# A change to a kernel

A Trainium2 kernel in Tile. Each change is traced through the code before it is run; then its result is given, and at the end why.

## The inputs

The reference program's inputs, by name, type and shape:

~~~text
x: float32 [384, 1024]
src: int32 [6528]
dst: int32 [6528]
edge_type_5: int32 [6528]
L0_gnn_edge_type_weights: float32 [4]
L0_gnn_wq: float32 [1024, 1024]
L0_gnn_bq: float32 [1024]
L0_gnn_wk: float32 [1024, 1024]
L0_gnn_bk: float32 [1024]
L0_gnn_wv: float32 [1024, 1024]
L0_gnn_bv: float32 [1024]
L0_gnn_wiq: float32 [1024, 1024]
L0_gnn_biq: float32 [1024]
L0_gnn_wik: float32 [1024, 1024]
L0_gnn_bik: float32 [1024]
L0_gnn_wiv: float32 [1024, 1024]
L0_gnn_biv: float32 [1024]
L0_gnn_wo: float32 [1024, 1024]
L0_gnn_bo: float32 [1024]
~~~

## The kernel

This version passes the check below. Parts that the changes do not touch are left out, as marked.

~~~python
from contextlib import ExitStack
import concourse.bass as bass
import concourse.tile as tile
from concourse import mybir
from concourse.masks import make_identity
from concourse._compat import with_exitstack
F32 = mybir.dt.float32
F32R = mybir.dt.float32r
# ... lines 9 to 14 stand in the diff
AX = mybir.AxisListType
N, D, NT, KT, NP = 384, 1024, 3, 8, 8
E = 6528
EC = E // 128
CELLS = N * N
EPS = 1e-5
@with_exitstack
def gnn_kernel(ctx: ExitStack, tc: tile.TileContext, x, edges, erows, etw, wq, wk, wv, wiq, wik, wiv, wo,
               bcol, bo, out):
    nc = tc.nc
    const = ctx.enter_context(tc.tile_pool(name="const", bufs=1))
    big = ctx.enter_context(tc.tile_pool(name="big", bufs=1))
    wpool = ctx.enter_context(tc.tile_pool(name="wpool", bufs=4))
    work = ctx.enter_context(tc.tile_pool(name="work", bufs=2))
    psum = ctx.enter_context(tc.tile_pool(name="psum", bufs=2, space=bass.MemoryType.PSUM))
# ... lines 30 to 52 stand in the diff
    def load(w):
        if w < NCH:
            n, m = chunks[w]
            raw[w] = wpool.tile([128, D], F32, tag="raw", name="raw", bufs=8)
            SP.dma_start(raw[w], W[n][m])
    cols = const.tile([128, 200], F32, name="cols")
    ncol = [0]
    def col(n=1):
# ... lines 61 to 67 stand in the diff
    t_g = {n: col() for n in ("k", "iq", "ik", "o")}
    def wscale(w):
        n = chunks[w][0]
        if n in u_g:
            return u_g[n]
        return u_u[:, unit_of[w]:unit_of[w] + 1]
    def planes_of(w):
        t = wpool.tile([128, 2, D], F16, tag="whl", name="whl", bufs=8)
        whl[w] = t[:, 0, :], t[:, 1, :]
    def hi(w, eng=None, c=slice(0, D)):
        if w < NCH:
            if w not in whl:
                planes_of(w)
            if eng is None:
                ACT.activation(whl[w][0][:, c], raw[w][:, c], AF.Copy, scale=wscale(w))
            else:
                eng.tensor_scalar(whl[w][0][:, c], raw[w][:, c], wscale(w), None, op0=OP.mult)
    def lo(w, eng=None, c=slice(0, D)):
        if w < NCH:
            (eng or DVE).scalar_tensor_tensor(whl[w][1][:, c], raw[w][:, c], wscale(w), whl[w][0][:, c],
# ... lines 88 to 94 stand in the diff
        DVE.tensor_scalar(dst, dst, floor, 2.0 ** -14, op0=OP.max, op1=OP.mult)
# ... lines 96 to 101 stand in the diff
    def bound_scale(i, ps):
        t, u, e = (a[:, i:i + 1] for a in (t_u, u_u, e_u))
# ... lines 104 to 120 stand in the diff
    xn = [xna[:, t * D:(t + 1) * D] for t in range(NT)]
    ert = work.tile([128, N], F32, tag="e", name="er", bufs=EB)
    er = ert[:, :2 * EC].bitcast(I32)
    bc = const.tile([128, 48], F32, name="bc")
    ew = const.tile([128, 4], F32, name="ew")
    ed = const.tile([128, 3 * EC], I32, name="ed")
    ACT.dma_start(ew, etw.partition_broadcast(128))
    for t in range(NT):
        if t == 2:
            load(0)
        SP.dma_start(xt[t], x[t * 128:(t + 1) * 128, :])
    SP.dma_start(er, erows)
    load(1)
    SP.dma_start(ed, edges)
    SP.dma_start(bc, bcol)
    for c in range(2, 7):
        load(c)
    ident = const.tile([128, 128], F32, name="ident")
    make_identity(nc, ident)
    upper = const.tile([128, 128], F32, name="upper")
    epsc, sq, dump, onec = (col() for _ in range(4))
    w8 = col(12)
    ones = onec.bitcast(BF16)[:, 0:1]
    EPSC = 2.0 ** -22
    DVE.memset(epsc, EPS * EPSC)
    ACT.activation(sq, epsc, AF.Exp)
    edge = const.tile([128, 4, EC], F32, name="edge")
# ... lines 148 to 150 left out
    tabs = [dram.tile([CELLS + 128, 1], F32, name=f"tab{g}") for g in range(NTAB)]
    ma = const.tile([128, NT, N], F32, name="ma")
    krow = dram.tile([EC, 128], F32, name="krow")
    zero = work.tile([128, N], F32, tag="e", name="zero", bufs=EB)
    mbt = {}
    def mask_consts():
        POOL.memset(ones, 1.0)
        POOL.memset(upper, 1.0)
        POOL.affine_select(upper, upper, pattern=[[1, 128]], compare_op=OP.is_gt, fill=0.0, base=0,
                           channel_multiplier=-1)
        POOL.iota(dump.bitcast(I32), pattern=[[0, 1]], base=CELLS, channel_multiplier=1)
        POOL.tensor_copy(w8[:, 8:9], dump.bitcast(I32))
        POOL.memset(zero, 0.0)
    def mask_fill():
        POOL.memset(ma, -3.0e38)
        for j in range(NT):
            POOL.tensor_scalar(ma[:, j, j * 128:(j + 1) * 128], ident, 3.0e38, -3.0e38, op0=OP.mult, op1=OP.add)
    def table_clear(g):
        SP.dma_start(tabs[g][:CELLS, :].rearrange("(j p m) o -> p j (m o)", p=128, m=N),
                     zero[:, None, :].to_broadcast([128, NT, N]))
    def mask_keys():
        POOL.tensor_copy(ed.bitcast(F32), ed)
        POOL.tensor_scalar(tmpe[:, 0, :], tmpe[:, 0, :], float(N), None, op0=OP.mult)
        POOL.tensor_tensor(key, tmpe[:, 0, :], tmpe[:, 1, :], OP.add)
    def softplus_a():
        DVE.tensor_scalar(w8[:, 0:4], ew, 0.0, None, op0=OP.max)
        DVE.scalar_tensor_tensor(w8[:, 4:8], ew, -1.0, ew, op0=OP.mult, op1=OP.min)
    def softplus_b():
        ACT.activation(w8[:, 4:8], w8[:, 4:8], AF.Exp)
        ACT.activation(w8[:, 4:8], w8[:, 4:8], AF.Ln, bias=1.0)
        ACT.activation(sq, epsc, AF.Sqrt)
    def softplus_c():
        DVE.tensor_tensor(w8[:, 4:8], w8[:, 4:8], w8[:, 0:4], OP.add)
        DVE.tensor_scalar(w8[:, 4:8], w8[:, 4:8], 8.0, 1.0e-37, op0=OP.mult, op1=OP.max)
    def mask_values():
        t, ty = tmpe[:, 0, :], tmpe[:, 2, :]
        POOL.tensor_scalar(val, ty, 0.0, w8[:, 7:8], op0=OP.is_equal, op1=OP.mult)
        for i in range(4):
            POOL.tensor_scalar(t, ty, float(i + 1), w8[:, 4 + i:5 + i], op0=OP.is_equal, op1=OP.mult)
            POOL.tensor_tensor(val, val, t, OP.add)
    krt = work.tile([128, N], F32, tag="e", name="kr", bufs=EB)
    kf = ert[:, :2 * EC]
    def key_rows():
        POOL.tensor_copy(kf, er)
        POOL.tensor_scalar(kf[:, :EC], kf[:, :EC], float(N), None, op0=OP.mult)
        POOL.tensor_tensor(krt[:, :EC], kf[:, :EC], kf[:, EC:], OP.add)
        SP.dma_start(krow.rearrange("c j -> (c j)").rearrange("(p e) -> p e", p=128), krt[:, :EC])
    rows = {}
    PA = 6
    sc_order = [r * RNG + j for j in range(RNG) for r in range(NTAB)]
    def parts(g):
        return [(r * RNG + g * PA, min(r * RNG + (g + 1) * PA, (r + 1) * RNG)) for r in range(NTAB)]
    krv = {}
    def key_load(g, s):
        if s == 0:
            krv[g] = work.tile([128, 2 * NT * N], F32, tag="pt", name="rows")
        c0, c1 = parts(g)[s]
        dst = krv[g][:, s * PA * 128:(s * PA + c1 - c0) * 128]
        for c in range(c0, c1):
            rows[c] = krv[g][:, (s * PA + c - c0) * 128:(s * PA + c - c0 + 1) * 128]
        SP.dma_start(dst, krow[c0:c1, :].rearrange("c j -> (c j)").partition_broadcast(128))
    def mask_base():
        for j in range(NT):
            d = work.tile([128, N], F32, tag="e", name="d", bufs=EB)
            POOL.tensor_tensor(d[:, :128], ident, w8[:, 7:8].to_broadcast([128, 128]), OP.mult)
# ... lines 216 to 222 stand in the diff
        k, n, i, t0 = (a.rearrange("p (r j) -> p r j", r=NTAB)[:, :, j0:j1] for a in (key, cnt, idx, tmpe[:, 0, :]))
        DVE.scalar_tensor_tensor(t0, n, 2.0 * CELLS, k, op0=OP.mult, op1=OP.add)
        DVE.tensor_scalar(i, t0, w8[:, 8:9], None, op0=OP.min)
    nde, nsc = [0], [0]
    def detects(n):
        for i in range(nde[0], min(EC, nde[0] + n)):
            mask_detect(sc_order[i])
            if i + 1 == NTAB * JI[1]:
                mask_index(JI.pop(0), JI[0])
            nde[0] = i + 1
    def scatters(n):
        for i in range(nsc[0], min(EC, nsc[0] + n)):
            c = sc_order[i]
            POOL.indirect_dma_start(out=tabs[c // RNG],
                                    out_offset=bass.IndirectOffsetOnAxis(ap=idx[:, c:c + 1], axis=0),
                                    in_=val[:, c:c + 1], in_offset=None)
            nsc[0] = i + 1
    def mask_load(g):
        assert nsc[0] == EC
        if g % 2 == 0:
            mbt["t"] = work.tile([128, 2, NT, N], F32, tag="pt", name="mbs")
        mbt[g] = mbt["t"][:, g % 2, :, :]
# ... lines 245 to 251 stand in the diff
        return lnt[:, 24 * t + i:24 * t + i + n]
    def ln_bn(t, h):
        DVE.bn_stats(lnt[:, 80 + 12 * t + 6 * h:86 + 12 * t + 6 * h], xt[t][:, h * 512:(h + 1) * 512])
    def ln_aggr(t):
        DVE.bn_aggr(lcol(t, 0, 2), lnt[:, 80 + 12 * t:92 + 12 * t].rearrange("p (a b) -> p a b", a=2))
        ACT.activation(lcol(t, 2), lcol(t, 1), AF.Sqrt, bias=epsc, scale=EPSC)
        POOL.tensor_scalar(lcol(t, 3), lcol(t, 1), EPSC, EPS * EPSC, op0=OP.mult, op1=OP.add)
    def ln_rstd(t):
        root, vq, inv, rstd = (lcol(t, i) for i in (2, 3, 4, 5))
        DVE.reciprocal(inv, root)
        DVE.scalar_tensor_tensor(root, vq, inv, root, op0=OP.mult, op1=OP.add)
        DVE.reciprocal(rstd, root)
        DVE.tensor_scalar(lcol(t, 6), lcol(t, 0), rstd, -1.0, op0=OP.mult, op1=OP.mult)
    def ln_norm(t, c0, c1, eng):
        src, dst = xt[t][:, c0:c1], xn[t][:, c0:c1]
        if eng is ACT:
            ACT.activation(dst, src, AF.Identity, bias=lcol(t, 6), scale=lcol(t, 5))
        else:
            eng.tensor_scalar(dst, src, lcol(t, 0), lcol(t, 5), op0=OP.subtract, op1=OP.mult)
    def ln_sub(t, c0, c1):
        POOL.tensor_tensor(xn[t][:, c0:c1], xt[t][:, c0:c1], lcol(t, 0).to_broadcast([128, c1 - c0]), OP.subtract)
    def ln_mul(t, c0, c1):
        POOL.tensor_tensor(xn[t][:, c0:c1], xn[t][:, c0:c1], lcol(t, 5).to_broadcast([128, c1 - c0]), OP.mult)
    def ln_turn(t, half):
        ps = lps[t, half] = bank("s" if t < 2 else "g")
        for j in range(4):
# ... lines 278 to 284 stand in the diff
            ACT.activation(hblk(t, half, 0), ps, AF.Relu)
        else:
            eng.tensor_scalar(hblk(t, half, 0), ps, 0.0, None, op0=OP.max)
    def ln_lo(t, half):
        DVE.scalar_tensor_tensor(hblk(t, half, 1), lps[t, half].rearrange("p (k n) -> p k n", k=4), 0.0,
                                 hblk(t, half, 0), op0=OP.max, op1=OP.subtract)
    def warm(n):
        for i in range(n):
            ps = bank("g")
            nc.tensor.transpose(ps[:, :128], ident, ident)
    mask_consts()
    softplus_a()
    softplus_b()
    warm(WARM[0])
    ln_bn(0, 0)
    ln_bn(0, 1)
    ln_aggr(0)
    ln_sub(0, 512, D)
    ln_bn(1, 0)
    ln_rstd(0)
    ln_norm(0, 0, 512, ACT)
    ln_mul(0, 512, D)
    ln_bn(1, 1)
    ln_aggr(1)
# ... lines 309 to 314 left out
    ln_norm(1, 512, D, DVE)
    bound_scale(0, bound_mm(0))
    warm(WARM[1])
    ln_turn(1, 0)
    ln_turn(1, 1)
    ln_hi(0, 0)
    ln_hi(0, 1)
    hi(0, DVE, slice(0, 512))
    hi(0, DVE, slice(512, D))
    ln_bn(2, 0)
    ln_bn(2, 1)
    ln_aggr(2)
    ln_hi(1, 0)
    ln_hi(1, 1)
    lo(0, c=slice(0, 512))
    ln_rstd(2)
    ln_norm(2, 0, 512, ACT)
    ln_norm(2, 512, D, DVE)
    lo(0, c=slice(512, D))
    warm(WARM[2])
    key_rows()
    for s in range(NTAB):
        key_load(0, s)
    mask_keys()
    def mm3(ps, lhi, llo, rhi, rlo, first, last):
        nc.tensor.matmul(ps, lhi, rhi, start=first, stop=False)
        nc.tensor.matmul(ps, lhi, rlo, start=False, stop=False)
# ... lines 342 to 353 stand in the diff
        ln_turn(2, 1)
        ln_hi(2, 0)
        ln_hi(2, 1)
        for t in range(2):
            for h in range(2):
                ln_lo(t, h)
        part(1, 0, 0, 256)
        own_sum(1)
        slot_pe(0, 2)
        part(0, 1, 0, 256)
        part(0, 0, 256, N)
        for h in range(2):
            ln_lo(2, h)
        hi(1)
        lo(1)
        part(1, 0, 256, N)
        slot_pe(0, 5)
        part(0, 1, 256, N)
    vk = home("B")
    vF = vk.rearrange("p (k n) -> p k n", k=KT)
    kT = vk.bitcast(F16).rearrange("p (a k n) -> p a k n", a=2, k=KT)
    vT = home("C", F16, 2 * KT * N).rearrange("p (a k n) -> p a k n", a=2, k=KT)
    qT = home("E", F16, 2 * KT * N).rearrange("p (a k n) -> p a k n", a=2, k=KT)
    fl = {"v": vF}
    pl = {"v": vT, "q": qT}
    BI = {"q": 0, "k": 1, "v": 2, "iq": 3, "ik": 4, "iv": 5}
    amax = {n: col(8) for n in "vqk"}
    top = {n: col() for n in "vqk"}
    t_x, u_x = ({n: col() for n in "vqk"} for _ in range(2))
    B_x, a_x = ({n: col() for n in ("k", "iq", "ik")} for _ in range(2))
    bsum = col(4)
    ksc = col()
    smx8 = col(8)
    ba = {n: col(8) for n in ("k", "iq", "ik")}
    t_A, u_A, t_out, nscale, cc, smx = (col() for _ in range(6))
    sA, bA = col(8), col(8)
    def bias(n):
        return bc[:, BI[n] * 8:BI[n] * 8 + 8]
    def evict(n, m, w, ps):
        if n == "k":
            f = work.tile([128, N], F32, tag="f", name="f", bufs=2)
            h, l = (kT[:, s, m, :] for s in range(2))
            ACT.activation(f, ps[:, :N], AF.Identity, bias=ba[n][:, m:m + 1], scale=2.0 ** -15)
        else:
            f = fl[n][:, m, :]
            ACT.activation(f, ps[:, :N], AF.Identity, bias=bias(n)[:, m:m + 1],
# ... lines 400 to 407 stand in the diff
        DVE.tensor_reduce(top[n], amax[n], axis=AX.X, op=OP.max)
    def x_turn(n):
        ps = bank("s")
        nc.tensor.transpose(ps[:, :128], top[n].to_broadcast([128, 128]), ident)
        return ps
    def x_scale(n, ps):
        DVE.tensor_reduce(top[n], ps[:, :128], axis=AX.X, op=OP.max)
        if n == "k":
            DVE.tensor_scalar(top[n], top[n], t_g[n], 32.0, op0=OP.mult, op1=OP.mult)
        pow2(t_x[n], top[n], 2.0 ** -10)
        DVE.reciprocal(u_x[n], t_x[n])
        if n != "v":
            DVE.tensor_scalar(B_x["i" + n], u_x[n], 2.0 ** -15, None, op0=OP.mult)
        if n == "k":
            DVE.tensor_scalar(ksc, B_x["ik"], t_g[n], 32.0, op0=OP.mult, op1=OP.mult)
    def x_hi(n, k):
        DVE.tensor_scalar(pl[n][:, 0, k, :], fl[n][:, k, :], u_x[n], None, op0=OP.mult)
    def x_lo(n, k):
        DVE.scalar_tensor_tensor(pl[n][:, 1, k, :], fl[n][:, k, :], u_x[n], pl[n][:, 0, k, :],
                                 op0=OP.mult, op1=OP.subtract)
    def bias_sums():
        for i, n in enumerate(("k", "iq", "ik", "iv")):
            ACT.activation(smx8, bias(n), AF.Abs, accum_out=bsum[:, i:i + 1])
    def bias_mm():
        ps = bank("s")
        nc.tensor.matmul(ps[:, 0:4], ones.to_broadcast([128, 128]),
                         bsum.bitcast(BF16).rearrange("p (c two) -> p c two", two=2)[:, :, 1], start=True, stop=True)
# ... lines 435 to 441 stand in the diff
    def g_scale(n, ps):
        DVE.tensor_reduce(smx, ps[:, 0:8], axis=AX.X, op=OP.max)
        if n != "o":
            i = ("k", "iq", "ik").index(n)
            DVE.scalar_tensor_tensor(smx, bsum[:, i:i + 1], B_x[n], smx, op0=OP.mult, op1=OP.add)
        pow2(t_g[n], smx, SMALL if n == "o" else 2.0 ** -10)
        DVE.reciprocal(u_g[n], t_g[n])
        if n != "o":
            DVE.tensor_scalar(a_x[n], u_g[n], B_x[n], None, op0=OP.mult)
            DVE.tensor_scalar(ba[n], bias(n), a_x[n], None, op0=OP.mult)
    def common_scale():
        DVE.tensor_tensor(cc, a_x["iq"], a_x["ik"], OP.mult)
        DVE.reciprocal(nscale, cc)
# ... lines 455 to 461 stand in the diff
        DVE.tensor_scalar(smx, smx, t_x["v"], 2.0 ** 30, op0=OP.mult, op1=OP.mult)
# ... lines 463 to 469 stand in the diff
    def out_scale():
        DVE.tensor_tensor(t_out, t_A, t_g["o"], OP.mult)
    own_at = {0: [2], 1: [3, 4], 2: [5, 6], 3: [7, 8], 4: [9]}
    hi_at = {1: [2], 2: [3], 3: [4, 5], 4: [6], 5: [7]}
# ... lines 474 to 493 stand in the diff
            q.pop(0)()
# ... lines 495 to 509 stand in the diff
    def slot_extra(w):
        if w in X_AT:
            x_top(X_AT[w])
        for n, k in PL_AT.get(w, []):
            x_hi(n, k)
            x_lo(n, k)
        if w == 0:
            mask_values()
        if w == 12:
            ACT.activation(sq, epsc, AF.Exp)
        if w < NTAB:
# ... lines 521 to 546 stand in the diff
            bias_mm()
        if k == 5 and w - 1 in X_AT:
            x_scale(X_AT[w - 1], x_turn(X_AT[w - 1]))
        if (w, k) in G_AT:
# ... lines 551 to 558 stand in the diff
            fl["q"] = home("D").rearrange("p (k n) -> p k n", k=KT)
        for m in range(8):
            slot_head(w)
            slot_extra(w)
            ps = bank("g")
            if w == 0:
# ... lines 565 to 590 stand in the diff
            if t == 1:
                flush(pend)
        w += 2
# ... lines 594 to 600 stand in the diff
        n, p = chunks[w]
        g = n[1]
        f = work.tile([128, N], F32, tag="f", name="f", bufs=2)
# ... lines 604 to 647 stand in the diff
        t, c0, c1 = OT[a]
        hh, ll = (z[:, c0:c1] for z in whl[WO + k])
        mm3(oacc[a][:, :c1 - c0], aoT[:, 0, k, t * 128:(t + 1) * 128], aoT[:, 1, k, t * 128:(t + 1) * 128],
            hh, ll, k == 0, k == KT - 1)
# ... lines 652 to 662 stand in the diff
        while todo:
            a, k = todo[0]
            if now[0] < max(o_step(k), wready[k], J + 1 if a > 2 else 0):
                yield 0
                continue
            todo.pop(0)
            if k == 0:
                oacc[a] = bank("g" if a < 3 else "s")
# ... lines 671 to 677 stand in the diff
            f = work.tile([128, 2 * NT * N], F32, tag="pt", name="pt").bitcast(F16)
            ptv.extend(f[:, j * 6 * N:(j + 1) * 6 * N].rearrange("p (c n) -> p c n", c=6) for j in range(2))
    def do_S(j):
        p, t = divmod(j, 3)
        q, k = qk2["q", p], qk2["k", p]
        sps[j] = [bank("s"), bank("s")]
        for i, (a, b) in enumerate(((0, 0), (0, 1), (1, 0))):
            for o in range(2):
                r = slice(o * 64, o * 64 + 64)
                nc.tensor.matmul(sps[j][o][:, :N], q[r, a, t * 128:(t + 1) * 128], k[r, b, :],
# ... lines 688 to 723 stand in the diff
        for k in range(3):
# ... lines 725 to 737 stand in the diff
        credit[0] += n
        while credit[0] > 0 and gens:
            try:
# ... lines 741 to 784 stand in the diff
        now[0] = 999
        fill(999)
    def finish(a):
        t, c0, c1 = OT[a]
        y = xall[:, t * D + c0:t * D + c1]
        DVE.scalar_tensor_tensor(y, oacc[a][:, :c1 - c0], t_out, y, op0=OP.mult, op1=OP.add)
        SP.dma_start(out[t * 128:(t + 1) * 128, c0:c1], y)
    for a in range(7):
        if a > 2:
            omm(a, 6)
        omm(a, 7)
        finish(a)
def kernel(x, src, dst, edge_type_5, L0_gnn_edge_type_weights, L0_gnn_wq, L0_gnn_bq, L0_gnn_wk, L0_gnn_bk,
           L0_gnn_wv, L0_gnn_bv, L0_gnn_wiq, L0_gnn_biq, L0_gnn_wik, L0_gnn_bik, L0_gnn_wiv, L0_gnn_biv,
           L0_gnn_wo, L0_gnn_bo):
    import numpy as np
    import concourse.bacc as bacc
    from concourse.bass_utils import run_bass_kernel_spmd
    def rows(w):
        return np.ascontiguousarray(np.asarray(w).reshape(8, 128, 8, 128).transpose(0, 3, 2, 1)).reshape(8, 128, 1024)
    def cols(w):
        return np.ascontiguousarray(np.asarray(w).T).reshape(8, 128, 1024)
    def units(w):
        t = np.ascontiguousarray(np.asarray(w).T).reshape(2, 4, 128, 4, 256)
        return np.ascontiguousarray(t.transpose(3, 0, 2, 1, 4)).reshape(8, 128, 1024)
    ins = {
        "x": np.asarray(x),
        "edges": np.ascontiguousarray(np.concatenate(
            [np.asarray(a).reshape(EC, 128).T for a in (src, dst, edge_type_5)], axis=1)),
        "erows": np.ascontiguousarray(np.concatenate([np.asarray(a).reshape(128, EC) for a in (src, dst)], axis=1)),
# ... lines 815 to 817 left out
        "wiv": units(L0_gnn_wiv), "wo": cols(L0_gnn_wo),
# ... lines 819 to 821 left out
        "bo": np.asarray(L0_gnn_bo),
# ... lines 823 to 825 left out
    for name, a in ins.items():
        arrays[f"in_{name}_dram"] = a
        args.append(nc.dram_tensor(f"in_{name}_dram", a.shape, mybir.dt.from_np(a.dtype), kind="ExternalInput").ap())
    args.append(nc.dram_tensor("out_0_dram", (N, D), F32, kind="ExternalOutput").ap())
# ... lines 830 to 833 left out
~~~

## The check

Each version is built for the chip and then run in the instruction-level simulator with its race detector on. The run must end, and the outputs must be finite and agree with the reference within bounds. A version can fail by a data race, a semaphore race, a deadlock, NaN or inf, wrong values, a read of memory that it has not written, or a refusal by the build. The simulator fills memory that was never written with NaN and refuses most reads of bytes that still belong to an earlier tile. Tile gives a tile its slot at its first write; tiles of one tag take their slots in the order in which the code first writes them, while other ready work may be reordered; a deadlock over slots is found when the kernel is built.

## Change 1, to the kernel above

~~~diff
--- before.py
+++ after.py
@@ -9,6 +9,7 @@
 I32 = mybir.dt.int32
 F16 = mybir.dt.float16
 PSC = 32768.0
+LN_PSC = 10.397207708399179
 BF16 = mybir.dt.bfloat16
 AF = mybir.ActivationFunctionType
 OP = mybir.AluOpType
@@ -30,23 +31,30 @@
     dram = ctx.enter_context(tc.tile_pool(name="dram", bufs=1, space=bass.MemoryType.DRAM))
     ctx.enter_context(tc.manual_schedule())
     EB = 6
+    LEAD = 100
     WARM = (20, 6, 0)
     NTAB, RNG = 3, EC // 3
     JI = [0, 1, 3, 5, 8, 11, 14, RNG]
-    DETECTS = (0, 3, 6, 2, 2, 2, 4, 4, 4, 2, 2, 2, 2, 2, 2, 2)
+    DETECTS = (0, 3, 6, 3, 3, 3, 3, 3)
     ACT, DVE, POOL, SP = nc.scalar, nc.vector, nc.gpsimd, nc.sync
     def bank(tag):
         return psum.tile([128, 512], F32, tag=tag, name=tag, bufs={"g": 3, "a": 1, "s": 4}[tag])
     def home(tag, dtype=F32, n=KT * N):
         return big.tile([128, n], dtype, tag=tag, name=tag)
+    IVP = {4: (4, 5), 7: (6, 7)}
     chunks = [(n, m) for n in ("v", "q", "k") for m in range(8)]
-    chunks += [("iv", j) for j in range(8)]
+    chunks += [("iv", j) for j in range(4)]
     for p in range(8):
         chunks += [("iq", p), ("ik", p)]
+        if p in IVP:
+            chunks += [("iv", j) for j in IVP[p]]
     chunks += [("o", k) for k in range(8)]
+    at = {c: i for i, c in enumerate(chunks)}
     NCH = len(chunks)
     W = {"v": wv, "q": wq, "k": wk, "iq": wiq, "ik": wik, "iv": wiv, "o": wo}
-    units = [[0], [1], [2], [3], [4, 5], [6, 7]] + [[c, c + 1] for c in (8, 10, 12, 14, 24, 26, 28, 30)]
+    units = [[0], [1], [2], [3], [4, 5], [6, 7]] + [[c, c + 1] for c in (8, 10, 12, 14)]
+    U0 = len(units)
+    units += [[at["iv", j], at["iv", j + 1]] for j in (0, 2, 4, 6)]
     unit_of = {c: i for i, u in enumerate(units) for c in u}
     WO = NCH - 8
     raw, whl = {}, {}
@@ -61,7 +69,8 @@
         c = ncol[0]
         ncol[0] += n
         return cols[:, c:c + n]
-    l1 = const.tile([128, 64], F32, name="l1")
+    l1 = const.tile([128, 68], F32, name="l1")
+    l1col = {at["iv", j]: 24 + j for j in range(8)}
     l1h = l1.bitcast(BF16).rearrange("p (c two) -> p c two", two=2)[:, :, 1]
     t_u, u_u, e_u, pw = col(18), col(18), col(18), col(4)
     u_g = {n: col() for n in ("k", "iq", "ik", "o")}
@@ -88,7 +97,7 @@
                                               op0=OP.mult, op1=OP.subtract)
     def own_sum(c):
         planes_of(c)
-        ACT.activation(whl[c][1].bitcast(BF16), raw[c], AF.Abs, accum_out=l1[:, c:c + 1])
+        ACT.activation(whl[c][1].bitcast(BF16), raw[c], AF.Abs, accum_out=l1[:, l1col.get(c, c):l1col.get(c, c) + 1])
     SMALL = 2.0 ** -100
     def pow2(dst, src, floor):
         DVE.tensor_scalar(dst.bitcast(I32), src.bitcast(I32), 0x7F800000, None, op0=OP.bitwise_and)
@@ -96,6 +105,7 @@
     def bound_mm(i):
         ps = bank("a" if i < 2 else "s")
         for j, c in enumerate(units[i]):
+            c = l1col.get(c, c)
             nc.tensor.matmul(ps[:, 0:1], ones.to_broadcast([128, 128]), l1h[:, c:c + 1],
                              start=(j == 0), stop=(j == len(units[i]) - 1))
         return ps
@@ -104,17 +114,22 @@
         pow2(t, ps[:, 0:1], SMALL)
         DVE.reciprocal(u, t)
         DVE.tensor_scalar(e, t, 2.0 ** -10, None, op0=OP.mult)
-    scans = [(n, m) for n in ("k", "iq", "ik", "o") for m in range(8)]
-    sbuf = {}
-    def scan_load(i):
-        if 0 <= i < 32:
-            n, m = scans[i]
+    scans = [(n, m, 32 + 8 * i + m) for i, n in enumerate(("k", "iq", "ik")) for m in range(8)]
+    scans += [("iv", m, 24 + m) for m in range(4, 8)] + [("o", m, 56 + m) for m in range(8)]
+    sbuf, nscan = {}, [0, 0]
+    def scan_load(n):
+        for i in range(nscan[0], min(nscan[0] + n, len(scans))):
+            name, m, _ = scans[i]
             sbuf[i] = wpool.tile([128, D], F32, tag="scan", name="scan", bufs=3)
-            SP.dma_start(sbuf[i], W[n][m])
-    def scan_sum(i):
-        if 0 <= i < 32:
-            t = sbuf.pop(i)
-            ACT.activation(t, t, AF.Abs, accum_out=l1[:, 32 + i:33 + i])
+            SP.dma_start(sbuf[i], W[name][m])
+            nscan[0] = i + 1
+    def scan_sum(n):
+        for i in range(nscan[1], min(nscan[1] + n, nscan[0])):
+            t, c = sbuf.pop(i), scans[i][2]
+            ACT.activation(t, t, AF.Abs, accum_out=l1[:, c:c + 1])
+            nscan[1] = i + 1
+    def scan_next():
+        scan_load(nscan[1] + 3 - nscan[0])
     xall = home("F", n=NT * D)
     xt = [xall[:, t * D:(t + 1) * D] for t in range(NT)]
     xna = home("D", n=NT * D)
@@ -216,7 +231,7 @@
             blk = ma[:, j, j * 128:(j + 1) * 128]
             POOL.tensor_tensor(blk, blk, d[:, :128], OP.add)
     def mask_detect(c):
-        jk = work.tile([128, 128], BF16, tag="junk", name="junk", bufs=2)
+        jk = work.tile([128, 128], BF16, tag="junk", name="junk", bufs=1)
         DVE.scalar_tensor_tensor(jk, rows[c], key[:, c:c + 1], upper,
                                  op0=OP.is_equal, op1=OP.mult, accum_out=cnt[:, c:c + 1])
     def mask_index(j0, j1):
@@ -245,7 +260,7 @@
         POOL.dma_start(mbt[g], tabs[g][:CELLS, :].rearrange("(j p m) o -> p j (m o)", p=128, m=N))
     def mask_select(g):
         DVE.copy_predicated(ma, mbt[g].bitcast(I32), mbt[g])
-    hT = home("A", F16, 2 * KT * N).rearrange("p (a k n) -> p a k n", a=2, k=KT)
+    hTs = [home(f"A{i}", F16, KT * N).rearrange("p (a k n) -> p a k n", a=2, k=4) for i in range(2)]
     lnt = work.tile([128, N], F32, tag="e", name="lnt", bufs=EB)
     lps = {}
     def lcol(t, i, n=1):
@@ -278,7 +293,7 @@
             k = half * 4 + j
             nc.tensor.transpose(ps[:, j * 128:(j + 1) * 128], xn[t][:, k * 128:(k + 1) * 128], ident)
     def hblk(t, half, s):
-        return hT[:, s, half * 4:half * 4 + 4, t * 128:(t + 1) * 128]
+        return hTs[half][:, s, :, t * 128:(t + 1) * 128]
     def ln_hi(t, half, eng=ACT):
         ps = lps[t, half].rearrange("p (k n) -> p k n", k=4)
         if eng is ACT:
@@ -342,12 +357,13 @@
         nc.tensor.matmul(ps, llo, rhi, start=False, stop=last)
     def colmm(ps, w, src, k):
         h, l = whl[w]
+        x, c = (src[k // 4], k % 4) if isinstance(src, list) else (src, k)
         mm3(ps[:, :N], h[:, k * 128:(k + 1) * 128], l[:, k * 128:(k + 1) * 128],
-            src[:, 0, k, :], src[:, 1, k, :], k == 0, k == KT - 1)
+            x[:, 0, c, :], x[:, 1, c, :], k == 0, k == KT - 1)
     def first_group(ps):
         def part(a, b, n0, n1):
             for k in range(KT):
-                nc.tensor.matmul(ps[:, n0:n1], whl[0][a][:, k * 128:(k + 1) * 128], hT[:, b, k, n0:n1],
+                nc.tensor.matmul(ps[:, n0:n1], whl[0][a][:, k * 128:(k + 1) * 128], hTs[k // 4][:, b, k % 4, n0:n1],
                                  start=(a == b == k == 0), stop=(a == 0 and b == 1 and k == KT - 1))
         part(0, 0, 0, 256)
         ln_turn(2, 0)
@@ -400,8 +416,8 @@
                            scale=e_u[:, unit_of[w]:unit_of[w] + 1])
         def rest():
             if n == "k":
-                DVE.tensor_copy(h, f)
-                POOL.tensor_tensor(l, f, h, OP.subtract)
+                ACT.activation(h, f, AF.Copy)
+                DVE.tensor_tensor(l, f, h, OP.subtract)
             DVE.tensor_reduce(amax[n][:, m:m + 1], f, axis=AX.X, op=OP.max, apply_absolute_value=True)
         post.append(rest)
     def x_top(n):
@@ -435,7 +451,7 @@
         DVE.tensor_copy(bsum, ps[:, 0:4])
         DVE.memset(B_x["k"], 1.0 / 32)
     def g_mm(n):
-        i = 32 + 8 * ("k", "iq", "ik", "o").index(n)
+        i = {"k": 32, "iq": 40, "ik": 48, "o": 56}[n]
         ps = bank("a" if n == "o" else "s")
         nc.tensor.matmul(ps[:, 0:8], ones.to_broadcast([128, 128]), l1h[:, i:i + 8], start=True, stop=True)
         return ps
@@ -455,7 +471,6 @@
         DVE.tensor_scalar(nscale, nscale, -0.125, None, op0=OP.mult)
     def mask_scale(j):
         DVE.tensor_scalar(ma[:, j, :], ma[:, j, :], cc, -3.0e38, op0=OP.mult, op1=OP.max)
-    U0 = unit_of[24]
     bob = {}
     def ao_scale():
         DVE.tensor_reduce(smx, t_u[:, U0:U0 + 4], axis=AX.X, op=OP.max)
@@ -463,7 +478,7 @@
         DVE.tensor_tensor(smx, smx, bsum[:, 3:4], OP.add)
         pow2(t_A, smx, SMALL)
         DVE.reciprocal(u_A, t_A)
-        DVE.tensor_scalar(pw[:, 0:1], u_A, t_x["v"], None, op0=OP.mult)
+        DVE.tensor_scalar(pw[:, 0:1], u_A, t_x["v"], PSC, op0=OP.mult, op1=OP.mult)
         for i in range(2):
             DVE.tensor_scalar(sA[:, i:8:2], t_u[:, U0:U0 + 4], pw[:, 0:1], None, op0=OP.mult)
         DVE.tensor_scalar(bA, bias("iv"), u_A, None, op0=OP.mult)
@@ -474,20 +489,21 @@
     bnd_at = {(0, 2): 1, (0, 5): 2, (1, 5): 3, (2, 5): 4, (3, 5): 5, (5, 2): 6}
     for c in range(10, 16):
         own_at[c - 5] = [c]
-    for c in range(24, 32):
+    for c in range(24, 28):
         own_at[c - 6] = [c]
-    for c in range(8, 34):
+    for c in range(8, 30):
         hi_at[c - 2] = [c]
-    for i in range(7, len(units)):
+    for i in range(7, U0 + 2):
         c = units[i][0]
         bnd_at[(c - 3, 2) if c < 16 else (c - 4, 5)] = i
-    SCAN0 = 5
-    X_AT = {9: "v", 17: "q", 25: "k"}
+    X_AT = {8: "v", 17: "q", 24: "k"}
     PL_AT = {}
     for i in range(8):
-        PL_AT[11 + i] = [("v", i)]
-        PL_AT.setdefault((19, 20, 22, 23, 25, 26, 28, 29)[i], []).append(("q", i))
-    G_AT = {(13, 2): "k", (21, 5): "iq", (29, 5): "ik"}
+        PL_AT[10 + i] = [("v", i)]
+        PL_AT[19 + i] = [("q", i)]
+    G_AT = {(12, 6): "k", (21, 5): "iq", (26, 2): "ik"}
+    def scans_at(w):
+        return 0 if w < 4 else 1 if w % 3 or w > 18 else 2
     pend, post = [], []
     def flush(q):
         while q:
@@ -495,15 +511,16 @@
     def slot_head(w):
         flush(pend)
         for c in hi_at.get(w, []):
-            hi(c, DVE if c % 3 == 1 and 3 < c < 34 else None)
+            hi(c, DVE if c in (4, 7, 9, 12, 15, 18) else None)
         for c in own_at.get(w, []):
             own_sum(c)
-        scan_sum(w - SCAN0)
+        scan_sum(scans_at(w))
         for c in hi_at.get(w, []):
             lo(c)
         flush(post)
         load(w + 7)
-        scan_load(w - SCAN0 + 3)
+        if w >= 1:
+            scan_next()
     def slot_mid(w, k):
         if (w, k) in bnd_at:
             bound_scale(bnd_at[w, k], bound_mm(bnd_at[w, k]))
@@ -521,26 +538,21 @@
             table_clear(w)
         if 3 <= w < 6:
             key_load(1, w - 3)
-        if 9 <= w < 12:
-            key_load(2, w - 9)
+        if 8 <= w < 11:
+            key_load(2, w - 8)
         if w == 13:
             mask_fill()
         if w == 16:
             mask_base()
         if w == 6:
             bias_sums()
-        if w < 24:
-            detects(DETECTS[w] if w < 16 else 2)
+        detects(DETECTS[min(w, len(DETECTS) - 1)])
         if w >= 3:
-            scatters(2)
-        if w >= 29:
-            mask_load(w - 29)
-        if w == 29:
-            bob["b"] = wpool.tile([128, D], F32, tag="scan", name="scan", bufs=3)
-            SP.dma_start(bob["b"], bo.partition_broadcast(128))
-        if w >= 31:
-            for t in range(NT):
-                POOL.tensor_tensor(xt[t], xt[t], bob["b"], OP.add)
+            scatters(2 + w % 2)
+        if 24 <= w < 27:
+            mask_load(w - 24)
+        if w >= 26:
+            mask_select(w - 26)
     def slot_pe(w, k):
         slot_mid(w, k)
         if w == 7 and k == 3:
@@ -551,8 +563,6 @@
             g_scale(G_AT[w, k], g_mm(G_AT[w, k]))
             if G_AT[w, k] == "ik":
                 common_scale()
-        if k == 5 and w == 28:
-            post.append(ao_scale)
     w = 0
     for n in ("v", "q", "k"):
         if n == "q":
@@ -565,26 +575,29 @@
                 first_group(ps)
             else:
                 for k in range(KT):
-                    colmm(ps, w, hT, k)
+                    colmm(ps, w, hTs, k)
                     slot_pe(w, k)
             pend.append(lambda n=n, m=m, w=w, ps=ps: evict(n, m, w, ps))
             w += 1
-    vhl = home("A", F16, NT * 2 * NP * 2 * 64).rearrange("p (t h s d) -> p t h s d", t=NT, h=2 * NP, s=2)
+    vhl = [home(f"A{i}", F16, NT * NP * 2 * 64).rearrange("p (t h s d) -> p t h s d", t=NT, h=NP, s=2)
+           for i in range(2)]
+    def v2_mm(ps, w, t, k):
+        h, l = (a[:, k % 4 * 256:k % 4 * 256 + 256] for a in whl[w + k // 4])
+        mm3(ps[:, :256], vT[:, 0, k, t * 128:(t + 1) * 128], vT[:, 1, k, t * 128:(t + 1) * 128], h, l,
+            k == 0, k == KT - 1)
     def v2_evict(u, t, ps):
         a = ps[:, :256].rearrange("p (a b) -> p a b", a=4)
-        h, l = (vhl[:, t, 4 * u:4 * u + 4, s, :] for s in range(2))
+        h, l = (vhl[u // 2][:, t, u % 2 * 4:u % 2 * 4 + 4, s, :] for s in range(2))
         ACT.activation(h, a, AF.Copy, scale=2.0 ** -15)
         DVE.scalar_tensor_tensor(l, a, 2.0 ** -15, h, op0=OP.mult, op1=OP.subtract)
-    for u in range(4):
+    for u in range(2):
         for t in range(NT):
             ps = bank("g")
             for k in range(KT):
                 if (t, k) in ((0, 0), (1, 4)):
                     slot_head(w + t)
                     slot_extra(w + t)
-                h, l = (a[:, k % 4 * 256:k % 4 * 256 + 256] for a in whl[w + k // 4])
-                mm3(ps[:, :256], vT[:, 0, k, t * 128:(t + 1) * 128], vT[:, 1, k, t * 128:(t + 1) * 128], h, l,
-                    k == 0, k == KT - 1)
+                v2_mm(ps, w, t, k)
                 if t != 1:
                     slot_pe(w + t // 2, k)
             pend.append(lambda u=u, t=t, ps=ps: v2_evict(u, t, ps))
@@ -594,7 +607,7 @@
     aoT = home("D", F16, 2 * KT * N).rearrange("p (a k n) -> p a k n", a=2, k=KT)
     qk2 = {}
     gps = {}
-    tasks, early = [], pend
+    early = pend
     now = [-1]
     W0 = w
     def qk_evict(w):
@@ -604,44 +617,70 @@
         ACT.activation(f, gps.pop(w)[:, :N], AF.Identity, bias=ba[n][:, p:p + 1],
                        scale=2.0 ** -15 if g == "q" else ksc)
         t = qk2[g, p] = work.tile([128, 2, N], F16, tag=g + "2", name=g + "2", bufs=3)
+        ACT.activation(t[:, 0, :], f, AF.Copy)
         def planes():
-            DVE.tensor_copy(t[:, 0, :], f)
             DVE.tensor_tensor(t[:, 1, :], f, t[:, 0, :], OP.subtract)
-        later.append(planes)
-    LOPOOL = ()
+        later.insert(0, planes)
     later, soon = [], []
-    def qk_head(w):
-        scan_sum(w - SCAN0)
-        scan_load(w - SCAN0 + 3)
-        for c in {W0: [w + 2], W0 + 1: [w + 2, w + 3]}.get(w, [w + 3]):
+    need, done, x = {}, {}, 0
+    for c in range(W0, NCH):
+        if c >= WO:
+            need[c] = x + 12 * (c - WO)
+        elif chunks[c][0] == "iv":
+            need[c] = x + 8 * (chunks[c][1] % 2)
+            x += 48 * (chunks[c][1] % 2)
+            done[c] = x if chunks[c][1] % 2 else x + 48
+        else:
+            need[c] = x
+            x += 24
+            done[c] = x
+    pos, nhi = [0], [W0 + 2]
+    def feed():
+        scan_sum(1)
+        scan_next()
+        for _ in range(2):
+            c = nhi[0]
+            if c == NCH or need[c] > pos[0] + LEAD or done.get(c - 8, 0) > pos[0]:
+                return
             hi(c)
             (soon if now[0] >= 0 else later).append(lambda c=c: (lo(c), load(c + 5)))
+            nhi[0] = c + 1
+            if c >= WO:
+                wready[c - WO] = now[0] + 2
+    def head():
+        if now[0] < 0:
+            flush(early)
+            feed()
+            flush(later)
     def fill_qk():
         nonlocal w
-        for p in range(8):
-            for n in ("iq", "ik"):
-                tasks.append(lambda w=w: qk_head(w))
+        while w < WO:
+            n, p = chunks[w]
+            if n == "iv":
+                for t in range(NT):
+                    ps = bank("g")
+                    for k in range(KT):
+                        v2_mm(ps, w, t, k)
+                        yield 2
+                    early.append(lambda u=p // 2, t=t, ps=ps: v2_evict(u, t, ps))
+                w += 2
+                continue
+            head()
+            gps[w] = bank("g")
+            for k in range(KT):
+                colmm(gps[w], w, qT if n == "iq" else kT, k)
                 if now[0] < 0:
-                    flush(early)
-                    flush(tasks)
-                    flush(later)
-                gps[w] = bank("g")
-                for k in range(KT):
-                    colmm(gps[w], w, qT if n == "iq" else kT, k)
-                    if now[0] < 0:
-                        more(w, k)
-                    if (w, k) == (W0 + 5, 5):
-                        ps = g_mm("o")
-                        early.append(lambda ps=ps: (g_scale("o", ps), out_scale()))
-                    yield 3
-                early.append(lambda w=w: qk_evict(w))
-                w += 1
+                    more(w, k)
+                yield 3
+            early.append(lambda w=w: qk_evict(w))
+            w += 1
     def more(w, k):
-        if k == 1 and w - W0 < 3:
-            mask_select(w - W0)
-        if k == 4 and w - W0 == 2:
-            for j in range(NT):
-                mask_scale(j)
+        if w == W0 + 1 and k in (1, 3):
+            bound_scale(U0 + 2 + k // 2, bound_mm(U0 + 2 + k // 2))
+        if w == W0 and k == 2:
+            mask_select(2)
+        if w == W0 and k > 4:
+            mask_scale(k - 5)
     OT = [(0, 0, 512), (0, 512, D), (1, 0, 512), (1, 512, D), (2, 0, 512), (2, 512, 768), (2, 768, D)]
     oacc = {}
     def omm(a, k):
@@ -652,11 +691,7 @@
         return 4 if c1 - c0 > 256 else 2
     def o_step(k):
         return 3 * k + 8
-    wready = [0, 0, 0] + [99] * 5
-    def wo_head(k):
-        hi(WO + k)
-        soon.append(lambda: (lo(WO + k), load(WO + k + 5)))
-        wready[k] = now[0] + 2
+    wready = [99] * 8
     def fill_o():
         todo = [(a, k) for k in range(6) for a in range(3)]
         todo += [(a, k) for k in range(6) for a in range(3, 7)] + [(a, 6) for a in range(3)]
@@ -671,7 +706,8 @@
             yield omm(a, k)
     J = 24
     ma_t = [ma[:, t, :] for t in range(NT)]
-    sps, es, sts, pls, avs, aof = {}, {}, {}, {}, {}, {}
+    sps, es, sts, pls, avs, sums, rb = {}, {}, {}, {}, {}, {}, {}
+    rrow = dram.tile([8, 2 * N], F32, name="rrow")
     ptv = []
     def pt_setup():
         for _ in range(2):
@@ -688,36 +724,34 @@
                                  start=(i == 0), stop=(i == 2))
     def do_ttr(j, o):
         if o == 0:
-            sts[j] = work.tile([128, 8], F32, tag="st", name="st", bufs=5)
+            sts[j] = work.tile([128, 2], F32, tag="st", name="st", bufs=5)
             es[j] = [work.tile([128, N], F32, tag="e", name="e", bufs=EB) for _ in range(2)]
+            if j % 3 == 0:
+                sums[j // 3] = work.tile([128, 12], F32, tag="sm", name="sm", bufs=3)
         DVE.tensor_tensor_reduce(es[j][o], sps[j][o][:, :N], ma_t[j % 3], nscale, 3.0e38, OP.add, OP.min,
                                  sts[j][:, o:o + 1])
+        if o == 1:
+            DVE.tensor_scalar(sts[j], sts[j], LN_PSC, None, op0=OP.add)
     def do_exp(j, o):
-        s = sts[j]
-        ACT.activation(es[j][o], es[j][o], AF.Exp, bias=s[:, o:o + 1], scale=-1.0, accum_out=s[:, 2 + o:3 + o])
-    def do_norm(j):
-        DVE.reciprocal(sts[j][:, 4:6], sts[j][:, 2:4])
-        DVE.tensor_scalar(sts[j][:, 4:6], sts[j][:, 4:6], PSC, None, op0=OP.mult)
-        for o in PO:
-            POOL.tensor_tensor(es[j][o], es[j][o], sts[j][:, 4 + o:5 + o].to_broadcast([128, N]), OP.mult)
+        p, t = divmod(j, 3)
+        c = 3 * o + t
+        ACT.activation(es[j][o], es[j][o], AF.Exp, bias=sts[j][:, o:o + 1], scale=-1.0, accum_out=sums[p][:, c:c + 1])
     def do_hi(j, o):
         if o == 0:
             pls[j] = [work.tile([128, 2, N], F16, tag="pp", name="pp", bufs=6) for _ in range(2)]
-        if o in PO:
-            DVE.tensor_copy(pls[j][o][:, 0, :], es[j][o])
-        else:
-            ACT.activation(pls[j][o][:, 0, :], es[j][o], AF.Copy, scale=sts[j][:, 4 + o:5 + o])
-    PO = (1,)
+        ACT.activation(pls[j][o][:, 0, :], es[j][o], AF.Copy)
     def do_lo(j, o):
-        if o in PO:
-            POOL.tensor_tensor(pls[j][o][:, 1, :], es[j][o], pls[j][o][:, 0, :], OP.subtract)
-        else:
-            DVE.scalar_tensor_tensor(pls[j][o][:, 1, :], es[j][o], sts[j][:, 4 + o:5 + o], pls[j][o][:, 0, :],
-                                     op0=OP.mult, op1=OP.subtract)
+        (POOL if o else DVE).tensor_tensor(pls[j][o][:, 1, :], es[j][o], pls[j][o][:, 0, :], OP.subtract)
     def do_turn(j, o):
         p, t = divmod(j, 3)
         SP.dma_start_transpose(ptv[(2 * p + o) % 4][:, :, t * 128:(t + 1) * 128],
                                pls[j][o].rearrange("p a n -> p (a n)"))
+    def do_row(p):
+        DVE.reciprocal(sums[p][:, 6:12], sums[p][:, 0:6])
+        SP.dma_start(rrow[p].rearrange("(c p) -> p c", p=128), sums[p][:, 6:12])
+        t = rb[p] = work.tile([128, N], F32, tag="rb", name="rb", bufs=2)
+        for o in range(2):
+            SP.dma_start(t[o * 64:o * 64 + 64, :], rrow[p, o * N:(o + 1) * N].partition_broadcast(64))
     TERMS = ((0, 0), (1, 0), (0, 1))
     def do_av(p):
         ps = avs[p] = bank("a")
@@ -725,13 +759,14 @@
             for j, (sv, sp) in enumerate(TERMS):
                 for o in range(2):
                     h = 2 * p + o
-                    nc.tensor.matmul(ps[o * 64:o * 64 + 64, :N], vhl[:, k, h, sv, :], ptv[h % 4][:, 3 * sp + k, :],
+                    nc.tensor.matmul(ps[o * 64:o * 64 + 64, :N], vhl[h // 8][:, k, h % 8, sv, :], ptv[h % 4][:, 3 * sp + k, :],
                                      start=(k == 0 and j == 0), stop=(k == 2 and j == 2))
     def do_ao(p):
-        f = aof[p] = work.tile([128, N], F32, tag="aof", name="aof")
-        ACT.activation(f, avs.pop(p)[:, :N], AF.Identity, scale=sA[:, p:p + 1], bias=bA[:, p:p + 1])
-        ACT.activation(aoT[:, 0, p, :], f, AF.Copy)
-        (DVE if p == 7 else POOL).tensor_tensor(aoT[:, 1, p, :], f, aoT[:, 0, p, :], OP.subtract)
+        f = rb.pop(p)
+        DVE.scalar_tensor_tensor(f, avs.pop(p)[:, :N], sA[:, p:p + 1], f, op0=OP.mult, op1=OP.mult)
+        ACT.activation(aoT[:, 0, p, :], f, AF.Identity, bias=bA[:, p:p + 1])
+        later.append(lambda: DVE.scalar_tensor_tensor(aoT[:, 1, p, :], f, bA[:, p:p + 1], aoT[:, 0, p, :],
+                                                      op0=OP.add, op1=OP.subtract))
     gens = [fill_qk(), fill_o()]
     credit = [0.0]
     def fill(n):
@@ -741,44 +776,57 @@
                 c = next(gens[0])
             except StopIteration:
                 gens.pop(0)
+                flush(early)
                 continue
             if c == 0:
                 credit[0] = 0.0
                 return
             credit[0] -= c
-    PRE, RATE = 84, 16
+            pos[0] += c
+    PRE, RATE = 66, 21
     fill(PRE)
     pt_setup()
     AVLAG = 6
-    WSTEPS = {18: 3, 19: 4, 20: 5, 22: 6, 23: 7}
     for j in range(J + 8):
         now[0] = j
         if j < J:
             do_S(j)
         fill(RATE / 2)
-        if 0 <= j - AVLAG and (j - AVLAG) % 3 == 0 and (j - AVLAG) // 3 < 8:
-            do_av((j - AVLAG) // 3)
+        pav = (j - AVLAG) // 3 if j >= AVLAG and (j - AVLAG) % 3 == 0 and j - AVLAG < J else None
+        if pav is not None:
+            do_av(pav)
         fill(RATE / 2)
         if 0 <= j - 1 < J:
-            do_hi(j - 1, 0)
+            for o in range(2):
+                do_hi(j - 1, o)
         flush(early)
         if j < J:
             for o in range(2):
                 do_ttr(j, o)
+            for o in range(2):
                 do_exp(j, o)
         if 0 <= j - 1 < J:
-            do_hi(j - 1, 1)
             for o in range(2):
                 do_lo(j - 1, o)
                 do_turn(j - 1, o)
+        if j % 3 == 0 and 0 < j <= J:
+            do_row(j // 3 - 1)
         flush(later)
-        if 0 <= j - AVLAG and (j - AVLAG) % 3 == 0 and (j - AVLAG) // 3 < 8:
-            do_ao((j - AVLAG) // 3)
-        if j < J:
-            do_norm(j)
-        flush(tasks)
-        if j in WSTEPS:
-            wo_head(WSTEPS[j])
+        if pav is not None:
+            do_ao(pav)
+        feed()
+        if j == 1:
+            ao_scale()
+        if j == 10:
+            g_scale("o", g_mm("o"))
+            out_scale()
+        if j == 20:
+            bob["b"] = wpool.tile([128, D], F32, tag="scan", name="scan", bufs=3)
+            SP.dma_start(bob["b"], bo.partition_broadcast(128))
+        if 24 <= j < 30:
+            t, h = divmod(j - 24, 2)
+            c = slice(h * 512, h * 512 + 512)
+            POOL.tensor_tensor(xt[t][:, c], xt[t][:, c], bob["b"][:, c], OP.add)
         later.extend(soon)
         soon.clear()
     while gens:
~~~

### Trace

**Step 1, the hunks in order.**
- Constants: `LN_PSC`, `LEAD`, `DETECTS`, and a chunk order with iv4,5 after p=4 and iv6,7 after p=7. `at`, `U0` and `units` follow from it.
- `l1` goes to 68 columns, with `l1col` remapping iv. `own_sum` and `bound_mm` use it.
- Scans become 36 counted items, in tag "scan" (3 slots).
- "junk" gets 1 slot. `hT` splits into tags A0 and A1. Evict of k moves engines.
- `g_mm` gets a column table. `pw` gains `PSC`. The `X_AT`, `PL_AT`, `G_AT`, mask and slot schedules move.
- `vhl` splits in two. `fill_qk` absorbs iv4..7. `feed` replaces `qk_head` and `wo_head`.
- Softmax is left unnormalised. `sums`, `rrow` and `rb` carry the reciprocals, and `do_ao` applies them.
- The main loop: PRE 66, RATE 21, bias add over j=24..29.

**Step 2, chunk numbers.** v 0-7, q 8-15, k 16-23, iv0-3 24-27, iq0 28, ik0 29, and so on to ik4 37. Then iv4,5 are 38,39; iq5..ik7 are 40-45; iv6,7 are 46,47; o is 48-55. `U0`=10. The iv units are [24,25], [26,27], [38,39], [46,47], index 13 at most, within `col(18)`. Two v2 units leave W0=28. `hi_at` covers 8..29, so chunk 29 is converted at w=27, and `nhi` starts at 30 with no gap.

**Step 3, scans.** Are the sums ready for each `g_mm`? Three loads go at w=1. Sums after w=4,5,6 number 1, 2, 4; w=12 gives 12, w=18 gives 20, w=21 gives 23, w=26 gives 28, w=27 gives 29. "k" at (12,6) needs 8, "iq" at (21,5) needs 16, "ik" at (26,2) needs 24. The iv4..7 items (24-27) are summed by w=26, and their bounds come at W0+1. The o items reach 32 over three heads and 36 at j=3; `g_mm("o")` is at j=10. Each load follows the sum three items back, so three slots hold. Columns: iv 24-31, k 32, iq 40, ik 48, o 56-63, disjoint and under 68.

**Step 4, scales.** v: `x_top` at 8. Does chunk 7's `amax` exist by then? `slot_head(8)` flushes `pend`, which appends `rest`, and flushes `post` later in the same head. `x_scale` comes at (9,5), planes from w=10. q: 17, (18,5), planes 19..26. k: 24, then (25,5), which sets `B_x["ik"]` before (26,2). `hi(28)` at w=26 follows iq's scale from 21. `hi(29)` at w=27 comes in t=1,k=4, after (26,2) in t=0. In order.

**Step 5, tile B shared by `vF` and `kT`.** At head 17, k's m=0 writes bytes 0..768 and 6144..6912. The second range is v's block 4, read at w=14. The block read last, v7 at w=17, starts at 10752 and is not reached until m=6. Clean.

**Step 6, mask.** Detect totals: 3, 9, 12, 15, 18 at w=1..5, then 3 per slot, 51 at w=16. Group 1 begins at w=6 (rows loaded 3-5), group 2 at w=12 (loaded 8-10). `krv[2]` takes the slot of `krv[0]`, whose 18 detects end at w=5. Index coverage is 9 at w=2, 15 at w=4, 24 at w=7, 33 at w=10, 42 at w=13. Scatter totals are 3 at w=3, 10 at 6, 18 at 9, 25 at 12, 33 at 15, 50 at 22, 51 at 23. Scatters never pass the index, and `assert nsc[0] == EC` holds at w=24. Selects at 26, 27 and (28,2) follow loads at 24, 25 and 26. `mask_scale` runs at k=5,6,7 of w=28, after the third select and after `common_scale`.

**Step 7, `feed`.** `need`: 30→48, 35→168, 38→240, 39→248, 46→432, 48→480, 55→564. At head 28 pos=0 and 30,31 convert; at head 29 pos=24 and 32,33 (120≤124); at head 30 pos=48 and 34 (144≤148) but not 35. PRE is 22 steps, so pos=66. Afterwards pos = 66+21(j+1): 87, 108, 129. Chunk 35 converts at j=0 and its `lo` at j=1, with pos 108 against need 168. Chunks 38,39 convert at j=3, after bounds 12 and 13. Chunk 48 converts at j=14 (480≤481), after `g_scale("o")` at j=10.
Slots of "whl": first writes run 20,24,21,25,22,26,23,27,28,29. Eight back from 29 is 24, from 33 is 26, from 36 is 28. All have had their matmuls, and `done` guards 36 onward. Chunks 54,55 need pos≥480, reached at j=19, so no circular wait arises. `wready = now+2` lies past the deferred `lo`.

**Step 8, q2/k2 and banks.** p=1 is complete at pos 96, in j=1; `do_S(3)` reads it. p=4 at 240 is used at j=12; p=7 at 432 is used at j=21, when pos already exceeds 480. q3's slot needs `do_S(2)`; chunk 34 ends at 168, in j=4. For "g", iv banks cost 16 units and a step fills 21, so at most three are open before `flush(early)`. At StopIteration the flush precedes the three `oacc` banks. "a": `g_mm("o")` at j=10 falls between `do_av` at 9 and 12.

**Step 9, `vhl[1]`.** u=2 ends at pos 288 (about j=10) and is first read by `do_av(4)` at j=18. u=3 ends at 480 (j=19) and is read at j=24. Each half is 3072 fp16, the size of `hTs[i]`, whose readers ended at w=23. `vT` in C has no later tile.

**Step 10, softmax arithmetic.** ln 32768 = 10.3972077, so exp peaks at about 32768, below fp16's limit. `sums` holds PSC·sum, its reciprocal times the PSC-scaled product loses PSC, and `pw` restores it. `do_ao`: f = av·sA·r, hi = f+bA, lo = (f+bA)−hi. Consistent. Bias `sts` is adjusted after both reduces and before both exps.

**Step 11, `rrow` and `rb`.** At j=3p+3, `do_row(p)` runs after the last exp for t=2, so columns 0:6 are written and 6:12 are filled by the reciprocal. Address c·128+p with c=3o+t gives o·384+t·128+p, matching the broadcast slices. Would the second DMA read stale DRAM? The same queue does not order them, as the Trainium skill's page on DMA bandwidth and descriptors says; `rrow` is a pool tile, so its read-after-write gets a semaphore. `rb` has two slots: p+2 at j=3p+9 follows the deferred lo at 3p+7. The store's DRAM side steps 128 elements, one descriptor per element. That page calls this slow and legal; whether the builder demands a flag is not printed.

**Step 12, output and names.** `aoT` lo lands at 3k+7, `o_step` is 3k+8. p=7 finishes at j=28, before the final `omm(a, 7)`. The D readers for q ended at w=26. `x` is rebound to 0 only after its last load; `colmm` has its own. Bias halves j=24..29 cover all of `xt`, with `bob` loaded at j=20. Space: `rb` replaces `aof` equally, "junk" gives back 256 bytes, "sm" and `l1` take about as much.

**Step 13, weighing.** No fault was found. The riskiest new access is the `rrow` round trip, closed by `rrow = dram.tile(...)` with tracked dependencies. The residual doubt is a builder refusal of that store's strided DRAM side. The forecast is a pass.

Verdict before the run: it passes the check (chance of passing: 82 in 100).

### Result

The version passed the check.

## Why change 1 passed

A near version read memory that it had not written, or went out of bounds:

~~~text
RuntimeError: Attempt to read data for sbuf tensor cols_74 (id: 6) accessed memory that's uninitialized
~~~

From that version to this one:

~~~diff
--- before.py
+++ after.py
@@ -818,5 +818,5 @@
         if j == 1:
             ao_scale()
-        if j == 14:
+        if j == 10:
             g_scale("o", g_mm("o"))
             out_scale()
~~~

Chunk 48, the first `"o"` chunk, is converted by `hi(c)`, which scales by `wscale(w)`, that is `u_g["o"]`, a column of `cols`. Only `g_scale("o", g_mm("o"))` writes it.

`feed()` admits a chunk once `need[c] > pos[0] + LEAD` is false. Chunk 48 has `need` 480. After `fill(PRE)` the position is 66, and each `j` adds 21. At j=13 it is 360, giving 460, which is too little. At j=14 it is 381, giving 481, and chunk 48 is converted. The other guard is also satisfied there, since `done[40]` is 312.

In the loop body `feed()` stands before the `if j == ...` block. With `if j == 14:` the conversion was therefore coded ahead of the write of its scale, and the run reported uninitialized memory in `cols_74`. The message names the tensor but not the column. `u_g["o"]` is the likely one, because the timing of this block is all that differs.

With `if j == 10:` the write comes four trips earlier. Its own inputs are ready: the 36 scans are all summed by j=3, and bank "a" is used between the `do_av` calls at 9 and 12. The deciding rule comes from the code and the message: a scale must be written, in code order, before the first conversion that reads it.

On a chip. No chip run of this version is shown, and a pass in the simulator leaves that open.

The trace in hindsight. The forecast was right. Step 7 decided this point: "Chunk 48 converts at j=14 (480≤481), after `g_scale("o")` at j=10". Recounted, both numbers hold, and the near version's failure bears them out. Step 3 supplied the other side, with the scan sums complete at j=3. Step 13 ranked the `rrow` round trip as the riskiest access and did not mention how little separates chunk 48 from its scale.

The result settles step 11's doubt about a builder refusal of the strided `rrow` store, since the version was built and passed. Step 11's claim that the pool tile's read-after-write gets a semaphore is consistent with the clean race check.

To carry over. When conversions move from fixed steps to a lookahead such as `pos[0] + LEAD`, compute the earliest trip that admits the first chunk of each scale group. Then check that the scale is written before it, including the order of the calls inside that trip.
